# A change to a kernel

A Trainium2 kernel in Tile for eight cores. Each change is traced through the code before it is run; then its result is given, and at the end why.

## The reference

~~~python
import numpy as np
import jax
import jax.numpy as jnp
def _softmax(x, axis=-1):
    return jax.nn.softmax(x, axis=axis)
def _gelu(x):
    return jax.nn.gelu(x, approximate=True)
def _silu(x):
    return jax.nn.silu(x)
def _sigmoid(x):
    return jax.nn.sigmoid(x)
def _layernorm(x, axis=-1, eps=1e-05):
    m = jnp.mean(x, axis=axis, keepdims=True)
    v = jnp.var(x, axis=axis, keepdims=True)
    return (x - m) / jnp.sqrt(v + eps)
def _scatter_add(tgt, idx, src, axis=0):
    return tgt.at[idx].add(src)
def _segment_sum(src, seg, n):
    return jax.ops.segment_sum(src, seg, n)
kernel_name = 'mk_adaln_d1_jaxref_r8_9ac680'
def setup_float32(seed: int=0):
    np.random.seed(seed)
    _w = jnp.asarray
    def _L0_attn_setup():
        import jax, jax.numpy as jnp
        import numpy as np
        B, S, D = (1, 512, 128)
        H, W = (16, 64)
        HD = D // H
        key = jax.random.key(0)
        k1, k2, k3 = jax.random.split(key, 3)
        x = jax.random.normal(k1, (B, S, D), dtype=jnp.float32)
        w_qkv = jax.random.normal(k2, (D, 3 * D), dtype=jnp.float32) * 0.02
        w_out = jax.random.normal(k3, (D, D), dtype=jnp.float32) * 0.02
        return {'x': x, 'w_qkv': w_qkv, 'w_out': w_out}
    _L0_attn_in = _L0_attn_setup()
    def _L0_ffn_setup():
        import jax, jax.numpy as jnp
        import numpy as np
        DIM = 128
        HID = 352
        E = 8
        TOPK = 2
        B, S = (4, 128)
        key = jax.random.key(0)
        k_x, k_g, k1, k2, k3 = jax.random.split(key, 5)
        scale_d = 1.0 / np.sqrt(DIM)
        scale_h = 1.0 / np.sqrt(HID)
        return {'x': jax.random.normal(k_x, (B, S, DIM), dtype=jnp.float32), 'Wg': jax.random.normal(k_g, (E, DIM), dtype=jnp.float32) * scale_d, 'W1': jax.random.normal(k1, (E, HID, DIM), dtype=jnp.float32) * scale_d, 'W3': jax.random.normal(k3, (E, HID, DIM), dtype=jnp.float32) * scale_d, 'W2': jax.random.normal(k2, (E, DIM, HID), dtype=jnp.float32) * scale_h}
    _L0_ffn_in = _L0_ffn_setup()
    _L0_c = _w((lambda *s: np.random.randn(*s).astype(np.float32) * 0.05)(8, 128))
    _L0_wmod = _w((lambda *s: np.random.randn(*s).astype(np.float32) * 0.05)(128, 6 * 128) * 128 ** (-0.5))
    _d = {'L0_attn_x': _L0_attn_in['x'], 'L0_attn_w_qkv': _L0_attn_in['w_qkv'], 'L0_attn_w_out': _L0_attn_in['w_out'], 'L0_ffn_Wg': _L0_ffn_in['Wg'], 'L0_ffn_W1': _L0_ffn_in['W1'], 'L0_ffn_W3': _L0_ffn_in['W3'], 'L0_ffn_W2': _L0_ffn_in['W2'], 'L0_c': _L0_c, 'L0_wmod': _L0_wmod}
    _x0 = _d['L0_attn_x']
    _d['L0_attn_x'] = jax.random.normal(jax.random.fold_in(jax.random.key(0), 1), (8, 256, 128), dtype=_x0.dtype)
    del _x0
    return _d
def reference_float32(L0_attn_x, L0_attn_w_qkv, L0_attn_w_out, L0_ffn_Wg, L0_ffn_W1, L0_ffn_W3, L0_ffn_W2, L0_c, L0_wmod):
    def _L0_attn_ref(x, w_qkv, w_out):
        import jax, jax.numpy as jnp
        import numpy as np
        B, S, D = (1, 512, 128)
        H, W = (16, 64)
        HD = D // H
        b, s, d = x.shape
        qkv = x @ w_qkv
        q, k, v = jnp.split(qkv, 3, axis=-1)
        to_heads = lambda t: t.reshape(b, s, H, HD).transpose(0, 2, 1, 3)
        q, k, v = map(to_heads, (q, k, v))
        C = s // W
        qc = q.reshape(b, H, C, W, HD)
        kc = k.reshape(b, H, C, W, HD)
        vc = v.reshape(b, H, C, W, HD)
        zero = jnp.zeros_like(kc[:, :, :1])
        k_prev = jnp.concatenate([zero, kc[:, :, :-1]], axis=2)
        v_prev = jnp.concatenate([jnp.zeros_like(vc[:, :, :1]), vc[:, :, :-1]], axis=2)
        kcat = jnp.concatenate([k_prev, kc], axis=3)
        vcat = jnp.concatenate([v_prev, vc], axis=3)
        scores = jnp.einsum('bhcqd,bhckd->bhcqk', qc, kcat) / HD ** 0.5
        wq = jnp.arange(W)
        jk = jnp.arange(2 * W)
        ci = jnp.arange(C)
        causal = wq[:, None] + W >= jk[None, :]
        valid = ci[:, None, None] * W + jk[None, None, :] - W >= 0
        mask = causal[None] & valid
        scores = jnp.where(mask[None, None], scores, -jnp.inf)
        attn = jax.nn.softmax(scores, axis=-1)
        out = jnp.einsum('bhcqk,bhckd->bhcqd', attn, vcat)
        out = out.reshape(b, H, s, HD).transpose(0, 2, 1, 3).reshape(b, s, d)
        return out @ w_out
    def _L0_ffn_ref(x, Wg, W1, W3, W2):
        import jax, jax.numpy as jnp
        import numpy as np
        DIM = 128
        HID = 352
        E = 8
        TOPK = 2
        B, S = (4, 128)
        Bsz, Ssz, D = x.shape
        xt = x.reshape(Bsz * Ssz, D)
        scores = xt @ Wg.T
        top_vals, top_idx = jax.lax.top_k(scores, TOPK)
        weights = jax.nn.softmax(top_vals, axis=-1)
        h1 = jnp.einsum('td,ehd->teh', xt, W1)
        h3 = jnp.einsum('td,ehd->teh', xt, W3)
        expert_out = jnp.einsum('teh,edh->ted', jax.nn.silu(h1) * h3, W2)
        idx = top_idx[:, :, None]
        sel = jnp.take_along_axis(expert_out, idx, axis=1)
        out = jnp.sum(sel * weights[:, :, None], axis=1)
        return out.reshape(Bsz, Ssz, D)
    x = L0_attn_x
    mod = (_silu(L0_c) @ L0_wmod).reshape(L0_c.shape[0], 6, 1, -1)
    sa, ca, ga, sb, cb, gb = (mod[:, 0], mod[:, 1], mod[:, 2], mod[:, 3], mod[:, 4], mod[:, 5])
    ga = (2 * (ga >= 0) - 1) * jnp.maximum(jnp.abs(ga), 0.25)
    gb = (2 * (gb >= 0) - 1) * jnp.maximum(jnp.abs(gb), 0.25)
    h = _layernorm(x, axis=-1) * (1 + ca) + sa
    x = x + ga * _L0_attn_ref(h, L0_attn_w_qkv, L0_attn_w_out)
    h = _layernorm(x, axis=-1) * (1 + cb) + sb
    x = x + gb * _L0_ffn_ref(h, L0_ffn_Wg, L0_ffn_W1, L0_ffn_W3, L0_ffn_W2)
    return x
_drawn_inputs = setup_float32
def setup_float32(seed=0):
    import zlib
    import numpy as np
    out = dict(_drawn_inputs(seed))
    spreads = {}
    factors = {'L0_attn_w_qkv': 8.0, 'L0_attn_w_out': 8.0}
    for name, (base, spread) in spreads.items():
        noise = np.random.default_rng([zlib.crc32(name.encode()), seed]).standard_normal(out[name].shape)
        drawn = base * np.exp(spread * noise) if base else spread * noise
        out[name] = jnp.asarray(drawn.astype(out[name].dtype))
    for name, factor in factors.items():
        out[name] = (out[name] * factor).astype(out[name].dtype)
    return out
def setup_inputs():
    return {k: jnp.asarray(v).astype(jnp.bfloat16) for k, v in setup_float32(0).items()}
def reference(**inputs):
    out = reference_float32(**{k: v.astype(jnp.float32) for k, v in inputs.items()})
    return jax.tree.map(lambda v: v.astype(jnp.bfloat16), out)
~~~

## The kernel

This version passes the check below.

~~~python
import concourse.bass as bass
import concourse.tile as tile
from concourse import mybir
BF = mybir.dt.bfloat16
F32 = mybir.dt.float32
ALU = mybir.AluOpType
AF = mybir.ActivationFunctionType
ET = mybir.EngineType
SH = ("core_a", "core_b", "hbm")
NEG = -1e30
def input_shard_spec():
    return {
        "L0_attn_x": (SH, None, None),
        "L0_c": (SH, None),
        "L0_ffn_W1": (SH, None, None),
        "L0_ffn_W3": (SH, None, None),
        "L0_ffn_W2": (SH, None, None),
    }
def kernel(tc, ins, outs):
    with tc.sbuf_pool(name="sb", bufs=1) as sb, \
         tc.tile_pool(name="ps", bufs=1, space=bass.MemoryType.PSUM) as pp:
        with tc.manual_schedule(engines={ET.PE, ET.Activation, ET.DVE, ET.Pool}):
            emit(tc, sb, pp, ins, outs[0])
def emit(tc, sb, pp, ins, out_d):
    nc = tc.nc
    V, S, G, T = nc.vector, nc.scalar, nc.gpsimd, nc.tensor
    x_d, c_d, wmod_d = ins["L0_attn_x"], ins["L0_c"], ins["L0_wmod"]
    wqkv_d, wout_d, wg_d = ins["L0_attn_w_qkv"], ins["L0_attn_w_out"], ins["L0_ffn_Wg"]
    w1_d, w3_d, w2_d = ins["L0_ffn_W1"], ins["L0_ffn_W3"], ins["L0_ffn_W2"]
    GRP = [list(range(8))]
    def bank(name, dt=F32):
        n = 512 if dt == F32 else 1024
        return pp.tile([128, n], dt, name=name, tag="b", bufs=7)
    def st(shape, dt, name):
        return sb.tile(shape, dt, name=name)
    x = st([128, 2, 128], BF, "x")
    nc.sync.dma_start(out=x[:], in_=x_d[0].rearrange("(t p) d -> p t d", p=128))
    wqkv = st([128, 384], BF, "wqkv")
    nc.scalar.dma_start(out=wqkv[:], in_=wqkv_d[:, :])
    ccol = st([128, 1], BF, "ccol")
    nc.sync.dma_start(out=ccol[:], in_=c_d[:, :].rearrange("o p -> p o"))
    wmod = st([128, 768], BF, "wmod")
    nc.scalar.dma_start(out=wmod[:], in_=wmod_d[:, :])
    S.preload_act_table_set("natural_log_exp_and_others")
    zb = st([128, 256], BF, "zb")
    V.memset(zb[:], 0.0)
    junk = pp.tile([128, 512], F32, name="junk", tag="junk", bufs=1)
    def warm(n):
        for _ in range(n):
            T.matmul(junk[:, 0:256], lhsT=zb[:, 0:128], rhs=zb[:], start=True, stop=True)
    w1r = st([128, 3, 128], BF, "w1r")
    w3r = st([128, 3, 128], BF, "w3r")
    w2r = st([128, 384], BF, "w2r")
    for wr_, wd in ((w1r, w1_d), (w3r, w3_d)):
        V.memset(wr_[96:128], 0.0)
        nc.sync.dma_start(out=wr_[0:117], in_=wd[0, 0:351].rearrange("(p c) d -> p c d", c=3))
    V.memset(w2r[:, 352:384], 0.0)
    nc.sync.dma_start(out=w2r[:, 0:352], in_=w2_d[0])
    for wr_, wd in ((w1r, w1_d), (w3r, w3_d)):
        nc.sync.dma_start(out=wr_[117:118, 0, :], in_=wd[0, 351:352])
    wout = st([128, 128], BF, "wout")
    nc.sync.dma_start(out=wout[:], in_=wout_d[:, :])
    wgr = st([8, 128], BF, "wgr")
    nc.sync.dma_start(out=wgr[:], in_=wg_d[:, :])
    eps = st([128, 1], F32, "eps")
    V.memset(eps[:], 1e-5)
    ident = st([128, 128], BF, "ident")
    V.memset(ident[:], 0.0)
    G.affine_select(out=ident[:], in_=ident[:], compare_op=ALU.not_equal, fill=1.0, base=0,
                    pattern=[[-1, 128]], channel_multiplier=1)
    mk = st([128, 2, 64], BF, "mk")
    V.memset(mk[:], 0.0)
    G.affine_select(out=mk[64:128], in_=mk[64:128], compare_op=ALU.is_ge, fill=NEG, base=0,
                    pattern=[[0, 2], [1, 64]], channel_multiplier=-1)
    mk0 = st([128, 2, 64], BF, "mk0")
    G.tensor_copy(out=mk0[:], in_=mk[:])
    G.memset(mk0[0:64, 0, :], NEG)
    wqv = st([128, 4, 4, 32], BF, "wqv")
    V.memset(wqv[:], 0.0)
    for j in range(4):
        G.tensor_copy(out=wqv[:, j, :, 8 * j:8 * j + 8],
                      in_=wqkv[:, 0:128].rearrange("p (g k) -> p g k", k=32)[:, :, 8 * j:8 * j + 8])
    hT = st([128, 320], BF, "hT")
    V.memset(hT[:, 0:64], 0.0)
    kT = st([128, 320], BF, "kT")
    V.memset(kT[:, 0:64], 0.0)
    om = st([128, 4, 32], BF, "om")
    V.memset(om[:], 0.0)
    for j in range(4):
        V.memset(om[:, j, 8 * j:8 * j + 8], 1.0)
    mhalf = st([128, 1], F32, "mhalf")
    V.memset(mhalf[:], -0.5)
    vm = st([128, 4, 4, 4, 32], BF, "vm")
    G.memset(vm[:, 0:2], 0.0)
    G.memset(vm[:, 2:4], 0.0)
    warm(10)
    st1 = st([128, 2, 6], F32, "st1")
    mv1 = st([128, 2, 2], F32, "mv1")
    xn1 = st([128, 2, 128], BF, "xn1")
    ec = st([128, 1], F32, "ec")
    e1 = st([128, 1], F32, "e1")
    er = st([128, 1], F32, "er")
    sc = st([128, 128], BF, "sc")
    l1 = st([128, 2], F32, "l1")
    r1 = st([128, 2], F32, "r1")
    S.activation(ec[:], ccol[:], AF.Exp, scale=-1.0)
    V.bn_stats(out=st1[:, 0, :], in_=x[:, 0, :])
    V.bn_stats(out=st1[:, 1, :], in_=x[:, 1, :])
    V.bn_aggr(out=mv1[:, 0, :], in_=st1[:, 0, :])
    V.bn_aggr(out=mv1[:, 1, :], in_=st1[:, 1, :])
    S.activation(l1[:], mv1[:, :, 1], AF.Ln, bias=eps[:])
    S.activation(r1[:], l1[:], AF.Exp, scale=-0.5)
    V.tensor_scalar(out=e1[:], in0=ec[:], scalar1=1.0, scalar2=None, op0=ALU.add)
    V.reciprocal(out=er[:], in_=e1[:])
    V.tensor_tensor(out=sc[:], in0=ccol[:, 0:1].to_broadcast([128, 128]), in1=er[:, 0:1].to_broadcast([128, 128]),
                    op=ALU.mult)
    mps = bank("mps")
    mcol = st([128, 4], F32, "mcol")
    for k, j in enumerate((0, 1, 3, 4)):
        T.matmul(mps[:, k:k + 1], lhsT=wmod[:, 128 * j:128 * j + 128], rhs=sc[:, 0:1], start=True, stop=True)
    xt = bank("xt", BF)
    for t in range(2):
        V.tensor_scalar(out=xn1[:, t, :], in0=x[:, t, :], scalar1=mv1[:, t, 0:1], scalar2=r1[:, t:t + 1],
                        op0=ALU.subtract, op1=ALU.mult)
        T.transpose(xt[:, 128 * t:128 * t + 128], xn1[:, t, :], ident[:])
        if t == 0:
            S.copy(mcol[:, 0:4:2], mps[:, 0:4:2])
            S.activation(mcol[:, 1:4:2], mps[:, 1:4:2], AF.Identity, bias=1.0)
    for t in range(2):
        V.tensor_scalar(out=hT[:, 64 + 128 * t:192 + 128 * t], in0=xt[:, 128 * t:128 * t + 128], scalar1=mcol[:, 1:2],
                        scalar2=mcol[:, 0:1], op0=ALU.mult, op1=ALU.add)
    qv = st([128, 4, 256], BF, "qv")
    def qk(t):
        cs = slice(64 + 128 * t, 192 + 128 * t)
        kps = bank("kps")
        T.matmul(kps[:, 0:128], lhsT=wqkv[:, 128:256], rhs=hT[:, cs], start=True, stop=True)
        qps = bank("qps")
        for j in range(4):
            T.matmul(qps[:, 128 * j:128 * j + 128], lhsT=wqv[:, j].rearrange("p g k -> p (g k)"), rhs=hT[:, cs],
                     start=True, stop=True)
        qs = qps[:].rearrange("p (j w) -> p j w", j=4)
        qd = qv[:, :, 128 * t:128 * t + 128]
        if t == 0:
            S.copy(kT[:, cs], kps[:, 0:128])
            V.tensor_copy(out=qd[:, 0:2], in_=qs[:, 0:2])
            S.copy(qd[:, 2:4], qs[:, 2:4])
        else:
            V.tensor_copy(out=kT[:, cs], in_=kps[:, 0:128])
            V.tensor_copy(out=qd, in_=qs)
    pt = st([128, 2, 4, 2, 4, 64], BF, "pt")
    qv4 = qv[:].rearrange("p j (c w) -> p j c w", w=64)
    atT = st([128, 2, 128], BF, "atT")
    rec = st([128, 2, 128], F32, "rec")
    SP = {}
    def masks(p):
        m = mk0 if p == 0 else mk
        SP[p] = [bank("sp%d" % g) for g in range(4)]
        for g in range(4):
            T.matmul(SP[p][g][:].rearrange("p (c j w) -> p c j w", c=2, j=4), lhsT=ident[:],
                     rhs=m[:].unsqueeze(2).to_broadcast([128, 2, 4, 64]), start=True, stop=False,
                     skip_group_check=True)
    def scores(p):
        for ci in range(2):
            c = 2 * p + ci
            for g in range(4):
                r = slice(32 * g, 32 * g + 32)
                T.matmul(SP[p][g][:, 256 * ci:256 * ci + 256].rearrange("p (j w) -> p j w", j=4),
                         lhsT=kT[r, 64 * c:64 * c + 128], rhs=qv4[r, :, c, :], start=False, stop=True,
                         skip_group_check=True)
    def exps(p, gs):
        for g in gs:
            S.activation(pt[:, p, g].rearrange("p c j w -> p (c j w)"), SP[p][g][:], AF.Exp, scale=8.0 ** -0.5)
    def attend(p):
        av = bank("av")
        for j in range(4):
            for g in range(4):
                T.matmul(av[32 * g:32 * g + 32, 128:256].rearrange("p (c w) -> p c w", c=2), lhsT=om[:, j, :],
                         rhs=pt[:, p, g, :, j, :], start=(j == 0), stop=(j == 3), skip_group_check=True,
                         tile_position=(0, 32 * g))
        for ci in range(2):
            for j in range(4):
                for g in range(4):
                    T.matmul(av[32 * g:32 * g + 32, 64 * ci:64 * ci + 64], lhsT=vm[:, 2 * p + ci, j, g, :],
                             rhs=pt[:, p, g, ci, j, :], start=(j == 0), stop=(j == 3), skip_group_check=True,
                             tile_position=(0, 32 * g))
        return av
    x1 = st([128, 2, 128], F32, "x1")
    xn2 = st([128, 2, 128], BF, "xn2")
    h2T = st([128, 2, 128], BF, "h2T")
    xw = st([128, 2, 8, 128], BF, "xw")
    sm = [st([128, 64], F32, "sm%d" % t) for t in range(2)]
    wr = st([128, 2, 8], BF, "wr")
    lnd = st([128, 128], F32, "lnd")
    def norm_out(t, av):
        if t == 0:
            S.activation(lnd[:], av[:, 128:256], AF.Ln)
            S.activation(rec[:, t, :], lnd[:], AF.Exp, scale=-1.0)
        else:
            V.reciprocal(out=rec[:, t, :], in_=av[:, 128:256])
        V.tensor_tensor(out=atT[:, t, :], in0=av[:, 0:128], in1=rec[:, t, :], op=ALU.mult)
        op = bank("op")
        T.matmul(op[:, 0:128], lhsT=atT[:, t, :], rhs=woutg[:], start=True, stop=True)
        return op
    def ln2_a(t, op):
        s = sm[t]
        V.tensor_tensor(out=x1[:, t, :], in0=op[:, 0:128], in1=x[:, t, :], op=ALU.add)
        V.bn_stats(out=s[:, 0:6], in_=x1[:, t, :])
        V.bn_aggr(out=s[:, 8:10], in_=s[:, 0:6])
        if t == 0:
            S.activation(s[:, 10:11], s[:, 9:10], AF.Ln, bias=eps[:])
            S.activation(s[:, 11:12], s[:, 10:11], AF.Exp, scale=-0.5)
        else:
            V.tensor_scalar(out=s[:, 10:11], in0=s[:, 9:10], scalar1=1e-5, scalar2=None, op0=ALU.add)
            G.tensor_tensor(out=s[:, 11:12], in0=s[:, 10:11], in1=mhalf[:], op=ALU.pow)
    def ln2_b(t):
        s = sm[t]
        V.tensor_scalar(out=xn2[:, t, :], in0=x1[:, t, :], scalar1=s[:, 8:9], scalar2=s[:, 11:12],
                        op0=ALU.subtract, op1=ALU.mult)
        xp = bank("xp", BF)
        T.transpose(xp[:, 0:128], xn2[:, t, :], ident[:])
        V.tensor_scalar(out=h2T[:, t, :], in0=xp[:, 0:128], scalar1=mcol[:, 3:4], scalar2=mcol[:, 2:3],
                        op0=ALU.mult, op1=ALU.add)
    def route_a(t):
        s = sm[t]
        rp = bank("rp")
        T.matmul(rp[:, 0:8], lhsT=h2T[:, t, :], rhs=wgT[:], start=True, stop=True)
        V.max(out=s[:, 16:24], in_=rp[:, 0:8])
        V.tensor_scalar(out=s[:, 24:25], in0=s[:, 16:17], scalar1=s[:, 17:18], scalar2=-0.5, op0=ALU.add, op1=ALU.mult)
        S.activation(s[:, 32:40], rp[:, 0:8], AF.Tanh, bias=s[:, 24:25])
        V.tensor_scalar(out=s[:, 40:48], in0=rp[:, 0:8], scalar1=s[:, 17:18], scalar2=0.5, op0=ALU.is_ge, op1=ALU.mult)
        V.scalar_tensor_tensor(out=wr[:, t, :], in0=s[:, 32:40], scalar=1.0, in1=s[:, 40:48], op0=ALU.add, op1=ALU.mult)
    def route_b(t, i):
        wp = bank("wp")
        for k in range(4):
            T.matmul(wp[:, 128 * k:128 * k + 128], lhsT=wr[:, t, 4 * i + k:4 * i + k + 1].to_broadcast([128, 128]),
                     rhs=ident[:], start=True, stop=True)
        V.tensor_tensor(out=xw[:, t, 4 * i:4 * i + 4, :], in0=wp[:].rearrange("p (e t) -> p e t", e=4),
                        in1=h2T[:, t, :].unsqueeze(1).to_broadcast([128, 4, 128]), op=ALU.mult)
    s1 = st([128, 2, 3, 8, 128], BF, "s1")
    gt = st([128, 2, 3, 8, 128], BF, "gt")
    wall = st([128, 3, 8, 384], BF, "wall")
    wloc = st([128, 3, 384], BF, "wloc")
    def flat(a):
        return a.rearrange("p a b -> p (a b)")
    def h1_stage(t, i, hf):
        h1 = bank("h1")
        for k in range(4):
            T.matmul(h1[:, 128 * k:128 * k + 128], lhsT=wall[:, i, 4 * hf + k, 0:128], rhs=h2T[:, t, :],
                     start=True, stop=True)
        S.activation(flat(s1[:, t, i, 4 * hf:4 * hf + 4, :]), h1[:], AF.Silu)
    def h3_stage(t, i, hf):
        h3 = bank("h3")
        for k in range(4):
            T.matmul(h3[:, 128 * k:128 * k + 128], lhsT=wall[:, i, 4 * hf + k, 128:256], rhs=xw[:, t, 4 * hf + k, :],
                     start=True, stop=True)
        V.tensor_tensor(out=flat(gt[:, t, i, 4 * hf:4 * hf + 4, :]), in0=h3[:],
                        in1=flat(s1[:, t, i, 4 * hf:4 * hf + 4, :]), op=ALU.mult)
    def y_stage(t, i, hf, y):
        for k in range(4):
            e = 4 * hf + k
            T.matmul(y[:, 0:128], lhsT=gt[:, t, i, e, :], rhs=wall[:, i, e, 256:384],
                     start=(i == 0 and e == 0), stop=(i == 2 and e == 7))
    ob = st([128, 2, 128], BF, "ob")
    yg = st([128, 2, 128], F32, "yg")
    allo = [st([128, 8, 128], BF, "allo%d" % t) for t in range(2)]
    units = [(i, hf) for i in range(3) for hf in range(2)]
    def finish(t, y):
        V.scalar_tensor_tensor(out=yg[:, t, :], in0=y[:, 0:128], scalar=4.0, in1=gab[:, 128:256],
                               op0=ALU.mult, op1=ALU.mult)
        V.tensor_tensor(out=ob[:, t, :], in0=yg[:, t, :], in1=x1[:, t, :], op=ALU.add)
        with tc.collective(replica_groups=GRP, shared_outs=[allo[t][:]], sems=1) as cc:
            cc.remote_dma_broadcast_einops(flat(allo[t][:]), ob[:, t, :], remote_sem=cc.sems[0],
                                           repeat="R (a b) f -> S (R a) (b f)", sizes={"a": 16, "b": 8})
            cc.wait_inc(cc.sems[0], 16, acquire=[allo[t][:]])
        nc.sync.dma_start(out=out_d[:, 128 * t:128 * t + 128, :].rearrange("r (a b) d -> r a (b d)", a=16),
                          in_=flat(allo[t][:]))
    masks(0)
    qk(0)
    scores(0)
    qk(1)
    exps(0, range(4))
    vps = bank("vps")
    for c in range(4):
        T.matmul(vps[:, 128 * c:128 * c + 128], lhsT=hT[:, 64 * c:64 * c + 128], rhs=wqkv[:, 256:384],
                 start=True, stop=True)
    vsrc = vps[:].rearrange("p (c g k) -> p c g k", g=4, k=32)
    for j in range(4):
        V.tensor_copy(out=vm[:, :, j, :, 8 * j:8 * j + 8], in_=vsrc[:, :, :, 8 * j:8 * j + 8])
    w2v = w2r[:].rearrange("p (k c) -> p c k", c=3)
    for i in range(3):
        wt = bank("wt", BF)
        T.transpose(wt[:, 0:128], w1r[:, i, :], ident[:])
        T.transpose(wt[:, 128:256], w3r[:, i, :], ident[:])
        T.transpose(wt[:, 256:384], w2v[:, i, :], ident[:])
        V.tensor_copy(out=wloc[:, i, :], in_=wt[:, 0:384])
    with tc.collective(replica_groups=GRP, shared_outs=[wall[:]], sems=3) as cc:
        for i in range(3):
            cc.remote_dma_broadcast_einops(wall[:, i], wloc[:, i], remote_sem=cc.sems[i], repeat="R p f -> S p R f")
        for i in range(3):
            cc.wait_inc(cc.sems[i], 16, acquire=[wall[:, i]])
    masks(1)
    scores(1)
    exps(1, range(2))
    gps = bank("gps")
    T.matmul(gps[:, 0:128], lhsT=sc[:], rhs=wmod[:, 256:384], start=True, stop=True)
    T.matmul(gps[:, 128:256], lhsT=sc[:], rhs=wmod[:, 640:768], start=True, stop=True)
    sg = st([128, 256], F32, "sg")
    ab = st([128, 256], F32, "ab")
    gab = st([128, 256], F32, "gab")
    V.tensor_scalar(out=sg[:], in0=gps[:, 0:256], scalar1=0.0, scalar2=0.5, op0=ALU.is_ge, op1=ALU.subtract)
    V.tensor_tensor(out=ab[:], in0=gps[:, 0:256], in1=sg[:], op=ALU.mult)
    V.scalar_tensor_tensor(out=gab[:], in0=ab[:], scalar=0.125, in1=sg[:], op0=ALU.max, op1=ALU.mult)
    woutg = st([128, 128], BF, "woutg")
    V.scalar_tensor_tensor(out=woutg[:], in0=wout[:], scalar=4.0, in1=gab[:, 0:128], op0=ALU.mult, op1=ALU.mult)
    wgt_ps = bank("wgt_ps", BF)
    T.transpose(wgt_ps[:, 0:8], wgr[:], ident[0:8, 0:8])
    wgT = st([128, 8], BF, "wgT")
    V.tensor_copy(out=wgT[:], in_=wgt_ps[:, 0:8])
    av0 = attend(0)
    op0 = norm_out(0, av0)
    exps(1, range(2, 4))
    ln2_a(0, op0)
    av1 = attend(1)
    S.preload_act_table_set("silu_and_others")
    ln2_b(0)
    route_a(0)
    h1_stage(0, *units[0])
    h1_stage(0, *units[1])
    route_b(0, 0)
    route_b(0, 1)
    op1 = norm_out(1, av1)
    h1_stage(0, *units[2])
    y0 = bank("y0")
    h3_stage(0, *units[0])
    h1_stage(0, *units[3])
    h3_stage(0, *units[1])
    y_stage(0, *units[0], y0)
    ln2_a(1, op1)
    h1_stage(0, *units[4])
    h3_stage(0, *units[2])
    y_stage(0, *units[1], y0)
    ln2_b(1)
    h1_stage(0, *units[5])
    h3_stage(0, *units[3])
    y_stage(0, *units[2], y0)
    route_a(1)
    h1_stage(1, *units[0])
    h3_stage(0, *units[4])
    y_stage(0, *units[3], y0)
    route_b(1, 0)
    h1_stage(1, *units[1])
    h3_stage(0, *units[5])
    y_stage(0, *units[4], y0)
    route_b(1, 1)
    h1_stage(1, *units[2])
    y_stage(0, *units[5], y0)
    y1 = bank("y1")
    h3_stage(1, *units[0])
    finish(0, y0)
    for u in range(1, 6):
        if u + 2 < 6:
            h1_stage(1, *units[u + 2])
        h3_stage(1, *units[u])
        y_stage(1, *units[u - 1], y1)
    y_stage(1, *units[5], y1)
    finish(1, y1)
~~~

## The check

Each version is built for the chip and then run in the instruction-level simulator with its race detector on. The run must end, and the outputs must be finite and agree with the reference within bounds. A version can fail by a data race, a semaphore race, a deadlock, NaN or inf, wrong values, a read of memory that it has not written, or a refusal by the build. The simulator fills memory that was never written with NaN and refuses most reads of bytes that still belong to an earlier tile. Tile gives a tile its slot at its first write; tiles of one tag take their slots in the order in which the code first writes them, while other ready work may be reordered; a deadlock over slots is found when the kernel is built.

## Change 1, to the kernel above

~~~diff
--- before.py
+++ after.py
@@ -28,26 +28,34 @@
     wqkv_d, wout_d, wg_d = ins["L0_attn_w_qkv"], ins["L0_attn_w_out"], ins["L0_ffn_Wg"]
     w1_d, w3_d, w2_d = ins["L0_ffn_W1"], ins["L0_ffn_W3"], ins["L0_ffn_W2"]
     GRP = [list(range(8))]
-    def bank(name, dt=F32):
-        n = 512 if dt == F32 else 1024
-        return pp.tile([128, n], dt, name=name, tag="b", bufs=7)
+    def bank(tag, name, dt=F32):
+        return pp.tile([128, 512 if dt == F32 else 1024], dt, name=name, tag=tag, bufs=1)
     def st(shape, dt, name):
         return sb.tile(shape, dt, name=name)
+    def flat(a):
+        return a.rearrange("p a b -> p (a b)")
+    S.preload_act_table_set("natural_log_exp_and_others")
     x = st([128, 2, 128], BF, "x")
     nc.sync.dma_start(out=x[:], in_=x_d[0].rearrange("(t p) d -> p t d", p=128))
-    wqkv = st([128, 384], BF, "wqkv")
-    nc.scalar.dma_start(out=wqkv[:], in_=wqkv_d[:, :])
     ccol = st([128, 1], BF, "ccol")
     nc.sync.dma_start(out=ccol[:], in_=c_d[:, :].rearrange("o p -> p o"))
     wmod = st([128, 768], BF, "wmod")
-    nc.scalar.dma_start(out=wmod[:], in_=wmod_d[:, :])
-    S.preload_act_table_set("natural_log_exp_and_others")
+    nc.sync.dma_start(out=wmod[:], in_=wmod_d[:, :])
+    wqkv = st([128, 384], BF, "wqkv")
+    nc.scalar.dma_start(out=wqkv[:], in_=wqkv_d[:, :])
     zb = st([128, 256], BF, "zb")
     V.memset(zb[:], 0.0)
-    junk = pp.tile([128, 512], F32, name="junk", tag="junk", bufs=1)
-    def warm(n):
-        for _ in range(n):
-            T.matmul(junk[:, 0:256], lhsT=zb[:, 0:128], rhs=zb[:], start=True, stop=True)
+    ident = st([128, 128], BF, "ident")
+    V.memset(ident[:], 0.0)
+    G.affine_select(out=ident[:], in_=ident[:], compare_op=ALU.not_equal, fill=1.0, base=0,
+                    pattern=[[-1, 128]], channel_multiplier=1)
+    mk = st([128, 2, 64], BF, "mk")
+    V.memset(mk[:], 0.0)
+    G.affine_select(out=mk[64:128], in_=mk[64:128], compare_op=ALU.is_ge, fill=NEG, base=0,
+                    pattern=[[0, 2], [1, 64]], channel_multiplier=-1)
+    mk0 = st([128, 2, 64], BF, "mk0")
+    G.tensor_copy(out=mk0[:], in_=mk[:])
+    G.memset(mk0[0:64, 0, :], NEG)
     w1r = st([128, 3, 128], BF, "w1r")
     w3r = st([128, 3, 128], BF, "w3r")
     w2r = st([128, 384], BF, "w2r")
@@ -64,22 +72,8 @@
     nc.sync.dma_start(out=wgr[:], in_=wg_d[:, :])
     eps = st([128, 1], F32, "eps")
     V.memset(eps[:], 1e-5)
-    ident = st([128, 128], BF, "ident")
-    V.memset(ident[:], 0.0)
-    G.affine_select(out=ident[:], in_=ident[:], compare_op=ALU.not_equal, fill=1.0, base=0,
-                    pattern=[[-1, 128]], channel_multiplier=1)
-    mk = st([128, 2, 64], BF, "mk")
-    V.memset(mk[:], 0.0)
-    G.affine_select(out=mk[64:128], in_=mk[64:128], compare_op=ALU.is_ge, fill=NEG, base=0,
-                    pattern=[[0, 2], [1, 64]], channel_multiplier=-1)
-    mk0 = st([128, 2, 64], BF, "mk0")
-    G.tensor_copy(out=mk0[:], in_=mk[:])
-    G.memset(mk0[0:64, 0, :], NEG)
     wqv = st([128, 4, 4, 32], BF, "wqv")
     V.memset(wqv[:], 0.0)
-    for j in range(4):
-        G.tensor_copy(out=wqv[:, j, :, 8 * j:8 * j + 8],
-                      in_=wqkv[:, 0:128].rearrange("p (g k) -> p g k", k=32)[:, :, 8 * j:8 * j + 8])
     hT = st([128, 320], BF, "hT")
     V.memset(hT[:, 0:64], 0.0)
     kT = st([128, 320], BF, "kT")
@@ -91,146 +85,208 @@
     mhalf = st([128, 1], F32, "mhalf")
     V.memset(mhalf[:], -0.5)
     vm = st([128, 4, 4, 4, 32], BF, "vm")
-    G.memset(vm[:, 0:2], 0.0)
-    G.memset(vm[:, 2:4], 0.0)
-    warm(10)
+    junk = bank("H", "junk")
+    def warm(n, t=None):
+        t = t or junk
+        for _ in range(n):
+            T.matmul(t[:, 0:256], lhsT=zb[:, 0:128], rhs=zb[:], start=True, stop=True)
+    pt = st([128, 2, 4, 2, 4, 64], BF, "pt")
+    SP = [[None] * 4, [None] * 4]
+    def mask(p, g, tag):
+        m = mk0 if p == 0 else mk
+        SP[p][g] = bank(tag, "sp%d" % g)
+        T.matmul(SP[p][g][:].rearrange("p (c j w) -> p c j w", c=2, j=4), lhsT=ident[:],
+                 rhs=m[:].unsqueeze(2).to_broadcast([128, 2, 4, 64]), start=True, stop=False,
+                 skip_group_check=True)
+    warm(8)
+    for g in range(4):
+        mask(0, g, "ABCD"[g])
     st1 = st([128, 2, 6], F32, "st1")
     mv1 = st([128, 2, 2], F32, "mv1")
     xn1 = st([128, 2, 128], BF, "xn1")
     ec = st([128, 1], F32, "ec")
     e1 = st([128, 1], F32, "e1")
     er = st([128, 1], F32, "er")
+    sc1 = st([128, 1], BF, "sc1")
     sc = st([128, 128], BF, "sc")
     l1 = st([128, 2], F32, "l1")
     r1 = st([128, 2], F32, "r1")
     S.activation(ec[:], ccol[:], AF.Exp, scale=-1.0)
-    V.bn_stats(out=st1[:, 0, :], in_=x[:, 0, :])
-    V.bn_stats(out=st1[:, 1, :], in_=x[:, 1, :])
-    V.bn_aggr(out=mv1[:, 0, :], in_=st1[:, 0, :])
-    V.bn_aggr(out=mv1[:, 1, :], in_=st1[:, 1, :])
-    S.activation(l1[:], mv1[:, :, 1], AF.Ln, bias=eps[:])
-    S.activation(r1[:], l1[:], AF.Exp, scale=-0.5)
     V.tensor_scalar(out=e1[:], in0=ec[:], scalar1=1.0, scalar2=None, op0=ALU.add)
+    for t in range(2):
+        V.bn_stats(out=st1[:, t, :], in_=x[:, t, :])
+        V.bn_aggr(out=mv1[:, t, :], in_=st1[:, t, :])
+        S.activation(l1[:, t:t + 1], mv1[:, t, 1:2], AF.Ln, bias=eps[:])
+        S.activation(r1[:, t:t + 1], l1[:, t:t + 1], AF.Exp, scale=-0.5)
     V.reciprocal(out=er[:], in_=e1[:])
-    V.tensor_tensor(out=sc[:], in0=ccol[:, 0:1].to_broadcast([128, 128]), in1=er[:, 0:1].to_broadcast([128, 128]),
-                    op=ALU.mult)
-    mps = bank("mps")
+    V.tensor_tensor(out=sc1[:], in0=ccol[:], in1=er[:], op=ALU.mult)
+    mps = bank("G", "mps")
     mcol = st([128, 4], F32, "mcol")
-    for k, j in enumerate((0, 1, 3, 4)):
-        T.matmul(mps[:, k:k + 1], lhsT=wmod[:, 128 * j:128 * j + 128], rhs=sc[:, 0:1], start=True, stop=True)
-    xt = bank("xt", BF)
+    for k, j in enumerate((0, 3, 1, 4)):
+        T.matmul(mps[:, k:k + 1], lhsT=wmod[:, 128 * j:128 * j + 128], rhs=sc1[:], start=True, stop=True)
+    xt = bank("E", "xt", BF)
     for t in range(2):
         V.tensor_scalar(out=xn1[:, t, :], in0=x[:, t, :], scalar1=mv1[:, t, 0:1], scalar2=r1[:, t:t + 1],
                         op0=ALU.subtract, op1=ALU.mult)
         T.transpose(xt[:, 128 * t:128 * t + 128], xn1[:, t, :], ident[:])
-        if t == 0:
-            S.copy(mcol[:, 0:4:2], mps[:, 0:4:2])
-            S.activation(mcol[:, 1:4:2], mps[:, 1:4:2], AF.Identity, bias=1.0)
-    for t in range(2):
-        V.tensor_scalar(out=hT[:, 64 + 128 * t:192 + 128 * t], in0=xt[:, 128 * t:128 * t + 128], scalar1=mcol[:, 1:2],
-                        scalar2=mcol[:, 0:1], op0=ALU.mult, op1=ALU.add)
+    S.copy(mcol[:, 0:2], mps[:, 0:2])
+    S.activation(mcol[:, 2:4], mps[:, 2:4], AF.Identity, bias=1.0)
+    V.tensor_scalar(out=hT[:, 64:192], in0=xt[:, 0:128], scalar1=mcol[:, 2:3], scalar2=mcol[:, 0:1],
+                    op0=ALU.mult, op1=ALU.add)
+    S.activation(hT[:, 192:320], xt[:, 128:256], AF.Identity, scale=mcol[:, 2:3], bias=mcol[:, 0:1])
+    for j in range(4):
+        G.tensor_copy(out=wqv[:, j, :, 8 * j:8 * j + 8],
+                      in_=wqkv[:, 0:128].rearrange("p (g k) -> p g k", k=32)[:, :, 8 * j:8 * j + 8])
+    G.tensor_tensor(out=sc[:], in0=ccol[:, 0:1].to_broadcast([128, 128]), in1=er[:, 0:1].to_broadcast([128, 128]),
+                    op=ALU.mult)
+    G.memset(vm[:, 0:2], 0.0)
+    G.memset(vm[:, 2:4], 0.0)
     qv = st([128, 4, 256], BF, "qv")
-    def qk(t):
+    wloc = st([128, 3, 384], BF, "wloc")
+    wall = st([128, 3, 8, 384], BF, "wall")
+    w2v = w2r[:].rearrange("p (k c) -> p c k", c=3)
+    wt01 = bank("F", "wt01", BF)
+    def wt(i, o):
+        T.transpose(o[:, 0:128], w1r[:, i, :], ident[:])
+        T.transpose(o[:, 128:256], w3r[:, i, :], ident[:])
+        T.transpose(o[:, 256:384], w2v[:, i, :], ident[:])
+    kps = bank("H", "kps")
+    def kq(t, qps):
         cs = slice(64 + 128 * t, 192 + 128 * t)
-        kps = bank("kps")
-        T.matmul(kps[:, 0:128], lhsT=wqkv[:, 128:256], rhs=hT[:, cs], start=True, stop=True)
-        qps = bank("qps")
+        T.matmul(kps[:, 128 * t:128 * t + 128], lhsT=wqkv[:, 128:256], rhs=hT[:, cs], start=True, stop=True)
         for j in range(4):
             T.matmul(qps[:, 128 * j:128 * j + 128], lhsT=wqv[:, j].rearrange("p g k -> p (g k)"), rhs=hT[:, cs],
                      start=True, stop=True)
-        qs = qps[:].rearrange("p (j w) -> p j w", j=4)
-        qd = qv[:, :, 128 * t:128 * t + 128]
-        if t == 0:
-            S.copy(kT[:, cs], kps[:, 0:128])
-            V.tensor_copy(out=qd[:, 0:2], in_=qs[:, 0:2])
-            S.copy(qd[:, 2:4], qs[:, 2:4])
-        else:
-            V.tensor_copy(out=kT[:, cs], in_=kps[:, 0:128])
-            V.tensor_copy(out=qd, in_=qs)
-    pt = st([128, 2, 4, 2, 4, 64], BF, "pt")
+    wt(1, wt01[:, 0:384])
+    wt(2, wt01[:, 384:768])
+    qps0 = bank("G", "qps0")
+    kq(0, qps0)
+    wt(0, xt[:, 256:640])
+    V.tensor_copy(out=wloc[:, 1, :], in_=wt01[:, 0:384])
+    S.copy(kT[:, 64:192], kps[:, 0:128])
+    V.tensor_copy(out=qv[:, 0:2, 0:128], in_=qps0[:, 0:256].rearrange("p (j w) -> p j w", j=2))
+    S.copy(qv[:, 2:4, 0:128], qps0[:, 256:512].rearrange("p (j w) -> p j w", j=2))
+    V.tensor_copy(out=wloc[:, 2, :], in_=wt01[:, 384:768])
+    qps1 = bank("F", "qps1")
+    kq(1, qps1)
+    S.copy(kT[:, 192:320], kps[:, 128:256])
+    V.tensor_copy(out=wloc[:, 0, :], in_=xt[:, 256:640])
+    CH = (1, 2, 0)
+    with tc.collective(replica_groups=GRP, shared_outs=[wall[:]], sems=3) as cc:
+        for k, i in enumerate(CH):
+            cc.remote_dma_broadcast_einops(wall[:, i], wloc[:, i], remote_sem=cc.sems[k], repeat="R p f -> S p R f")
+        for k, i in enumerate(CH):
+            cc.wait_inc(cc.sems[k], 16, acquire=[wall[:, i]])
     qv4 = qv[:].rearrange("p j (c w) -> p j c w", w=64)
     atT = st([128, 2, 128], BF, "atT")
     rec = st([128, 2, 128], F32, "rec")
-    SP = {}
-    def masks(p):
-        m = mk0 if p == 0 else mk
-        SP[p] = [bank("sp%d" % g) for g in range(4)]
-        for g in range(4):
-            T.matmul(SP[p][g][:].rearrange("p (c j w) -> p c j w", c=2, j=4), lhsT=ident[:],
-                     rhs=m[:].unsqueeze(2).to_broadcast([128, 2, 4, 64]), start=True, stop=False,
-                     skip_group_check=True)
-    def scores(p):
+    def scores(p, gs):
         for ci in range(2):
             c = 2 * p + ci
-            for g in range(4):
+            for g in gs:
                 r = slice(32 * g, 32 * g + 32)
                 T.matmul(SP[p][g][:, 256 * ci:256 * ci + 256].rearrange("p (j w) -> p j w", j=4),
                          lhsT=kT[r, 64 * c:64 * c + 128], rhs=qv4[r, :, c, :], start=False, stop=True,
                          skip_group_check=True)
-    def exps(p, gs):
-        for g in gs:
-            S.activation(pt[:, p, g].rearrange("p c j w -> p (c j w)"), SP[p][g][:], AF.Exp, scale=8.0 ** -0.5)
-    def attend(p):
-        av = bank("av")
+    def exps(p, g):
+        S.activation(pt[:, p, g].rearrange("p c j w -> p (c j w)"), SP[p][g][:], AF.Exp, scale=8.0 ** -0.5)
+    def attend(p, av, gs):
         for j in range(4):
-            for g in range(4):
+            for g in gs:
                 T.matmul(av[32 * g:32 * g + 32, 128:256].rearrange("p (c w) -> p c w", c=2), lhsT=om[:, j, :],
                          rhs=pt[:, p, g, :, j, :], start=(j == 0), stop=(j == 3), skip_group_check=True,
                          tile_position=(0, 32 * g))
         for ci in range(2):
             for j in range(4):
-                for g in range(4):
+                for g in gs:
                     T.matmul(av[32 * g:32 * g + 32, 64 * ci:64 * ci + 64], lhsT=vm[:, 2 * p + ci, j, g, :],
                              rhs=pt[:, p, g, ci, j, :], start=(j == 0), stop=(j == 3), skip_group_check=True,
                              tile_position=(0, 32 * g))
-        return av
-    x1 = st([128, 2, 128], F32, "x1")
+    scores(0, range(4))
+    for g in range(4):
+        exps(0, g)
+    vps = bank("E", "vps")
+    for c in range(4):
+        T.matmul(vps[:, 128 * c:128 * c + 128], lhsT=hT[:, 64 * c:64 * c + 128], rhs=wqkv[:, 256:384],
+                 start=True, stop=True)
+    vsrc = vps[:].rearrange("p (c g k) -> p c g k", g=4, k=32)
+    for j in range(4):
+        V.tensor_copy(out=vm[:, :, j, :, 8 * j:8 * j + 8], in_=vsrc[:, :, :, 8 * j:8 * j + 8])
+    V.tensor_copy(out=qv[:, :, 128:256], in_=qps1[:].rearrange("p (j w) -> p j w", j=4))
+    mask(1, 0, "G")
+    mask(1, 1, "H")
+    gps = bank("F", "gps")
+    T.matmul(gps[:, 0:128], lhsT=sc[:], rhs=wmod[:, 256:384], start=True, stop=True)
+    T.matmul(gps[:, 128:256], lhsT=sc[:], rhs=wmod[:, 640:768], start=True, stop=True)
+    sg = st([128, 256], F32, "sg")
+    ab = st([128, 256], F32, "ab")
+    gab = st([128, 256], F32, "gab")
+    gb = st([128, 128], BF, "gb")
+    woutg = st([128, 128], BF, "woutg")
+    wgT = st([128, 8], BF, "wgT")
+    V.tensor_scalar(out=sg[:], in0=gps[:, 0:256], scalar1=0.0, scalar2=0.5, op0=ALU.is_ge, op1=ALU.subtract)
+    V.tensor_tensor(out=ab[:], in0=gps[:, 0:256], in1=sg[:], op=ALU.mult)
+    V.scalar_tensor_tensor(out=gab[:], in0=ab[:], scalar=0.125, in1=sg[:], op0=ALU.max, op1=ALU.mult)
+    V.scalar_tensor_tensor(out=woutg[:], in0=wout[:], scalar=4.0, in1=gab[:, 0:128], op0=ALU.mult, op1=ALU.mult)
+    G.tensor_scalar(out=gb[:], in0=gab[:, 128:256], scalar1=4.0, scalar2=None, op0=ALU.mult)
+    scores(1, (0, 1))
+    mask(1, 2, "A")
+    mask(1, 3, "B")
+    scores(1, (2, 3))
+    wgt_ps = bank("F", "wgt_ps", BF)
+    T.transpose(wgt_ps[:, 0:8], wgr[:], ident[0:8, 0:8])
+    av0 = bank("E", "av0")
+    attend(0, av0, range(4))
+    for g in range(4):
+        exps(1, g)
     xn2 = st([128, 2, 128], BF, "xn2")
     h2T = st([128, 2, 128], BF, "h2T")
     xw = st([128, 2, 8, 128], BF, "xw")
     sm = [st([128, 64], F32, "sm%d" % t) for t in range(2)]
     wr = st([128, 2, 8], BF, "wr")
     lnd = st([128, 128], F32, "lnd")
-    def norm_out(t, av):
+    Y = [None, None]
+    def out_proj(t, av, tag):
         if t == 0:
+            V.reciprocal(out=rec[:, t, :], in_=av[:, 128:256])
+        else:
             S.activation(lnd[:], av[:, 128:256], AF.Ln)
             S.activation(rec[:, t, :], lnd[:], AF.Exp, scale=-1.0)
-        else:
-            V.reciprocal(out=rec[:, t, :], in_=av[:, 128:256])
         V.tensor_tensor(out=atT[:, t, :], in0=av[:, 0:128], in1=rec[:, t, :], op=ALU.mult)
-        op = bank("op")
-        T.matmul(op[:, 0:128], lhsT=atT[:, t, :], rhs=woutg[:], start=True, stop=True)
-        return op
-    def ln2_a(t, op):
+        Y[t] = bank(tag, "y%d" % t)
+        T.matmul(Y[t][:, 0:128], lhsT=ident[:], rhs=x[:, t, :], start=True, stop=False, skip_group_check=True)
+        T.matmul(Y[t][:, 0:128], lhsT=atT[:, t, :], rhs=woutg[:], start=False, stop=True, skip_group_check=True)
+    def ln2_stats(t):
         s = sm[t]
-        V.tensor_tensor(out=x1[:, t, :], in0=op[:, 0:128], in1=x[:, t, :], op=ALU.add)
-        V.bn_stats(out=s[:, 0:6], in_=x1[:, t, :])
+        V.bn_stats(out=s[:, 0:6], in_=Y[t][:, 0:128])
         V.bn_aggr(out=s[:, 8:10], in_=s[:, 0:6])
         if t == 0:
             S.activation(s[:, 10:11], s[:, 9:10], AF.Ln, bias=eps[:])
             S.activation(s[:, 11:12], s[:, 10:11], AF.Exp, scale=-0.5)
         else:
-            V.tensor_scalar(out=s[:, 10:11], in0=s[:, 9:10], scalar1=1e-5, scalar2=None, op0=ALU.add)
+            G.tensor_tensor(out=s[:, 10:11], in0=s[:, 9:10], in1=eps[:], op=ALU.add)
             G.tensor_tensor(out=s[:, 11:12], in0=s[:, 10:11], in1=mhalf[:], op=ALU.pow)
-    def ln2_b(t):
+    def ln2_apply(t, tag):
         s = sm[t]
-        V.tensor_scalar(out=xn2[:, t, :], in0=x1[:, t, :], scalar1=s[:, 8:9], scalar2=s[:, 11:12],
+        V.tensor_scalar(out=xn2[:, t, :], in0=Y[t][:, 0:128], scalar1=s[:, 8:9], scalar2=s[:, 11:12],
                         op0=ALU.subtract, op1=ALU.mult)
-        xp = bank("xp", BF)
+        xp = bank(tag, "xp", BF)
         T.transpose(xp[:, 0:128], xn2[:, t, :], ident[:])
-        V.tensor_scalar(out=h2T[:, t, :], in0=xp[:, 0:128], scalar1=mcol[:, 3:4], scalar2=mcol[:, 2:3],
+        V.tensor_scalar(out=h2T[:, t, :], in0=xp[:, 0:128], scalar1=mcol[:, 3:4], scalar2=mcol[:, 1:2],
                         op0=ALU.mult, op1=ALU.add)
-    def route_a(t):
+    def route(t, tag):
         s = sm[t]
-        rp = bank("rp")
+        rp = bank(tag, "rp")
         T.matmul(rp[:, 0:8], lhsT=h2T[:, t, :], rhs=wgT[:], start=True, stop=True)
         V.max(out=s[:, 16:24], in_=rp[:, 0:8])
-        V.tensor_scalar(out=s[:, 24:25], in0=s[:, 16:17], scalar1=s[:, 17:18], scalar2=-0.5, op0=ALU.add, op1=ALU.mult)
-        S.activation(s[:, 32:40], rp[:, 0:8], AF.Tanh, bias=s[:, 24:25])
+        S.activation(s[:, 24:25], s[:, 17:18], AF.Tanh, scale=-1.0, bias=s[:, 16:17])
         V.tensor_scalar(out=s[:, 40:48], in0=rp[:, 0:8], scalar1=s[:, 17:18], scalar2=0.5, op0=ALU.is_ge, op1=ALU.mult)
-        V.scalar_tensor_tensor(out=wr[:, t, :], in0=s[:, 32:40], scalar=1.0, in1=s[:, 40:48], op0=ALU.add, op1=ALU.mult)
-    def route_b(t, i):
-        wp = bank("wp")
+        V.scalar_tensor_tensor(out=s[:, 32:40], in0=rp[:, 0:8], scalar=s[:, 16:17], in1=s[:, 40:48], op0=ALU.is_ge,
+                               op1=ALU.subtract)
+        V.scalar_tensor_tensor(out=wr[:, t, :], in0=s[:, 32:40], scalar=s[:, 24:25], in1=s[:, 40:48], op0=ALU.mult,
+                               op1=ALU.add)
+    def weigh(t, i, tag):
+        wp = bank(tag, "wp")
         for k in range(4):
             T.matmul(wp[:, 128 * k:128 * k + 128], lhsT=wr[:, t, 4 * i + k:4 * i + k + 1].to_broadcast([128, 128]),
                      rhs=ident[:], start=True, stop=True)
@@ -238,129 +294,76 @@
                         in1=h2T[:, t, :].unsqueeze(1).to_broadcast([128, 4, 128]), op=ALU.mult)
     s1 = st([128, 2, 3, 8, 128], BF, "s1")
     gt = st([128, 2, 3, 8, 128], BF, "gt")
-    wall = st([128, 3, 8, 384], BF, "wall")
-    wloc = st([128, 3, 384], BF, "wloc")
-    def flat(a):
-        return a.rearrange("p a b -> p (a b)")
-    def h1_stage(t, i, hf):
-        h1 = bank("h1")
+    w2g = st([128, 3, 8, 128], BF, "w2g")
+    def scale_w2(i):
+        G.tensor_tensor(out=w2g[:, i], in0=wall[:, i, :, 256:384], in1=gb[:].unsqueeze(1).to_broadcast([128, 8, 128]),
+                        op=ALU.mult)
+    def h1_stage(t, i, hf, tag):
+        h1 = bank(tag, "h1")
         for k in range(4):
             T.matmul(h1[:, 128 * k:128 * k + 128], lhsT=wall[:, i, 4 * hf + k, 0:128], rhs=h2T[:, t, :],
                      start=True, stop=True)
         S.activation(flat(s1[:, t, i, 4 * hf:4 * hf + 4, :]), h1[:], AF.Silu)
-    def h3_stage(t, i, hf):
-        h3 = bank("h3")
+    def h3_stage(t, i, hf, tag):
+        h3 = bank(tag, "h3")
         for k in range(4):
             T.matmul(h3[:, 128 * k:128 * k + 128], lhsT=wall[:, i, 4 * hf + k, 128:256], rhs=xw[:, t, 4 * hf + k, :],
                      start=True, stop=True)
         V.tensor_tensor(out=flat(gt[:, t, i, 4 * hf:4 * hf + 4, :]), in0=h3[:],
                         in1=flat(s1[:, t, i, 4 * hf:4 * hf + 4, :]), op=ALU.mult)
-    def y_stage(t, i, hf, y):
+    def y_stage(t, i, hf):
         for k in range(4):
             e = 4 * hf + k
-            T.matmul(y[:, 0:128], lhsT=gt[:, t, i, e, :], rhs=wall[:, i, e, 256:384],
-                     start=(i == 0 and e == 0), stop=(i == 2 and e == 7))
+            T.matmul(Y[t][:, 0:128], lhsT=gt[:, t, i, e, :], rhs=w2g[:, i, e, :], start=False, stop=True,
+                     skip_group_check=True)
     ob = st([128, 2, 128], BF, "ob")
-    yg = st([128, 2, 128], F32, "yg")
     allo = [st([128, 8, 128], BF, "allo%d" % t) for t in range(2)]
-    units = [(i, hf) for i in range(3) for hf in range(2)]
-    def finish(t, y):
-        V.scalar_tensor_tensor(out=yg[:, t, :], in0=y[:, 0:128], scalar=4.0, in1=gab[:, 128:256],
-                               op0=ALU.mult, op1=ALU.mult)
-        V.tensor_tensor(out=ob[:, t, :], in0=yg[:, t, :], in1=x1[:, t, :], op=ALU.add)
+    units = [(i, hf) for i in CH for hf in range(2)]
+    def finish(t):
+        V.tensor_copy(out=ob[:, t, :], in_=Y[t][:, 0:128])
         with tc.collective(replica_groups=GRP, shared_outs=[allo[t][:]], sems=1) as cc:
             cc.remote_dma_broadcast_einops(flat(allo[t][:]), ob[:, t, :], remote_sem=cc.sems[0],
                                            repeat="R (a b) f -> S (R a) (b f)", sizes={"a": 16, "b": 8})
             cc.wait_inc(cc.sems[0], 16, acquire=[allo[t][:]])
         nc.sync.dma_start(out=out_d[:, 128 * t:128 * t + 128, :].rearrange("r (a b) d -> r a (b d)", a=16),
                           in_=flat(allo[t][:]))
-    masks(0)
-    qk(0)
-    scores(0)
-    qk(1)
-    exps(0, range(4))
-    vps = bank("vps")
-    for c in range(4):
-        T.matmul(vps[:, 128 * c:128 * c + 128], lhsT=hT[:, 64 * c:64 * c + 128], rhs=wqkv[:, 256:384],
-                 start=True, stop=True)
-    vsrc = vps[:].rearrange("p (c g k) -> p c g k", g=4, k=32)
-    for j in range(4):
-        V.tensor_copy(out=vm[:, :, j, :, 8 * j:8 * j + 8], in_=vsrc[:, :, :, 8 * j:8 * j + 8])
-    w2v = w2r[:].rearrange("p (k c) -> p c k", c=3)
-    for i in range(3):
-        wt = bank("wt", BF)
-        T.transpose(wt[:, 0:128], w1r[:, i, :], ident[:])
-        T.transpose(wt[:, 128:256], w3r[:, i, :], ident[:])
-        T.transpose(wt[:, 256:384], w2v[:, i, :], ident[:])
-        V.tensor_copy(out=wloc[:, i, :], in_=wt[:, 0:384])
-    with tc.collective(replica_groups=GRP, shared_outs=[wall[:]], sems=3) as cc:
-        for i in range(3):
-            cc.remote_dma_broadcast_einops(wall[:, i], wloc[:, i], remote_sem=cc.sems[i], repeat="R p f -> S p R f")
-        for i in range(3):
-            cc.wait_inc(cc.sems[i], 16, acquire=[wall[:, i]])
-    masks(1)
-    scores(1)
-    exps(1, range(2))
-    gps = bank("gps")
-    T.matmul(gps[:, 0:128], lhsT=sc[:], rhs=wmod[:, 256:384], start=True, stop=True)
-    T.matmul(gps[:, 128:256], lhsT=sc[:], rhs=wmod[:, 640:768], start=True, stop=True)
-    sg = st([128, 256], F32, "sg")
-    ab = st([128, 256], F32, "ab")
-    gab = st([128, 256], F32, "gab")
-    V.tensor_scalar(out=sg[:], in0=gps[:, 0:256], scalar1=0.0, scalar2=0.5, op0=ALU.is_ge, op1=ALU.subtract)
-    V.tensor_tensor(out=ab[:], in0=gps[:, 0:256], in1=sg[:], op=ALU.mult)
-    V.scalar_tensor_tensor(out=gab[:], in0=ab[:], scalar=0.125, in1=sg[:], op0=ALU.max, op1=ALU.mult)
-    woutg = st([128, 128], BF, "woutg")
-    V.scalar_tensor_tensor(out=woutg[:], in0=wout[:], scalar=4.0, in1=gab[:, 0:128], op0=ALU.mult, op1=ALU.mult)
-    wgt_ps = bank("wgt_ps", BF)
-    T.transpose(wgt_ps[:, 0:8], wgr[:], ident[0:8, 0:8])
-    wgT = st([128, 8], BF, "wgT")
-    V.tensor_copy(out=wgT[:], in_=wgt_ps[:, 0:8])
-    av0 = attend(0)
-    op0 = norm_out(0, av0)
-    exps(1, range(2, 4))
-    ln2_a(0, op0)
-    av1 = attend(1)
+    scale_w2(CH[0])
+    out_proj(0, av0, "C")
+    V.tensor_scalar(out=wgT[:], in0=wgt_ps[:, 0:8], scalar1=0.5, scalar2=None, op0=ALU.mult)
+    ln2_stats(0)
+    scale_w2(CH[1])
+    av1 = bank("E", "av1")
+    attend(1, av1, range(4))
+    out_proj(1, av1, "D")
     S.preload_act_table_set("silu_and_others")
-    ln2_b(0)
-    route_a(0)
-    h1_stage(0, *units[0])
-    h1_stage(0, *units[1])
-    route_b(0, 0)
-    route_b(0, 1)
-    op1 = norm_out(1, av1)
-    h1_stage(0, *units[2])
-    y0 = bank("y0")
-    h3_stage(0, *units[0])
-    h1_stage(0, *units[3])
-    h3_stage(0, *units[1])
-    y_stage(0, *units[0], y0)
-    ln2_a(1, op1)
-    h1_stage(0, *units[4])
-    h3_stage(0, *units[2])
-    y_stage(0, *units[1], y0)
-    ln2_b(1)
-    h1_stage(0, *units[5])
-    h3_stage(0, *units[3])
-    y_stage(0, *units[2], y0)
-    route_a(1)
-    h1_stage(1, *units[0])
-    h3_stage(0, *units[4])
-    y_stage(0, *units[3], y0)
-    route_b(1, 0)
-    h1_stage(1, *units[1])
-    h3_stage(0, *units[5])
-    y_stage(0, *units[4], y0)
-    route_b(1, 1)
-    h1_stage(1, *units[2])
-    y_stage(0, *units[5], y0)
-    y1 = bank("y1")
-    h3_stage(1, *units[0])
-    finish(0, y0)
-    for u in range(1, 6):
-        if u + 2 < 6:
-            h1_stage(1, *units[u + 2])
-        h3_stage(1, *units[u])
-        y_stage(1, *units[u - 1], y1)
-    y_stage(1, *units[5], y1)
-    finish(1, y1)
+    ln2_apply(0, "F")
+    h1 = iter("GHABGHABGHABGHAB")
+    h3 = iter("EFEFEFEFEFEFEFEF")
+    U = [(t, i, hf) for t in range(2) for i, hf in units]
+    route(0, "G")
+    h1_stage(*U[0], "H")
+    h1_stage(*U[1], "A")
+    ln2_stats(1)
+    scale_w2(CH[2])
+    weigh(0, 0, "E")
+    h1_stage(*U[2], "B")
+    weigh(0, 1, "F")
+    ln2_apply(1, "G")
+    n1 = 3
+    HB = "GHAB"
+    for k in range(12):
+        if k == 1:
+            route(1, "G")
+        if k == 2:
+            weigh(1, 0, "G")
+        if k == 3:
+            weigh(1, 1, "G")
+        h3_stage(*U[k], "EF"[k % 2])
+        if k + 3 < 12:
+            h1_stage(*U[k + 3], "HAB"[(k + 3) % 3])
+        if k >= 1:
+            y_stage(*U[k - 1])
+        if k == 7:
+            finish(0)
+    y_stage(*U[11])
+    finish(1)
~~~

### Trace

1. Diff in order.
- `bank`: one tag "b" with 7 slots plus junk becomes tags A to H with `bufs=1`.
- Loads: `wmod` moves to the sync queue; `ident`, `mk` and `mk0` are built earlier; the `wqv` copies, `vm` memsets and `sc` move later on Pool.
- `mask(p,g,tag)` replaces `masks`; the first four run before layernorm 1.
- `sc1` is new; the `mcol` column order becomes (0,3,1,4); the second half of `hT` moves to ScalarE.
- Weight transposes go into `wt01` and `xt[:, 256:640]`; the chunk order is `CH=(1,2,0)`.
- `out_proj` puts x and the attention output in `Y[t]`; `x1` and `yg` disappear; `y_stage` accumulates onto `Y[t]` with `w2g`.
- `route` uses halved `wgT` and one tanh per token.
- A new tail loop has fixed tags.

2. Space. Each bank tile is 512×4 or 1024×2 = 2048 bytes, one bank. Eight tags at one slot make 8 banks, the whole of PSUM by the Trainium skill's PSUM page; `junk` now lives in H. SBUF gains `w2g` (6144 bytes) and small tiles while losing `x1` and `yg`, so growth is small.

3. Can a one-slot tag deadlock? The sequences of first writes are:
- A: sp0, sp2 of p=1, then h1 units 1, 4, 7, 10.
- B: sp1, sp3 of p=1, h1 units 2, 5, 8, 11.
- C: sp2, `Y[0]`. D: sp3, `Y[1]`.
- E: `xt`, `vps`, `av0`, `av1`, wp, even h3.
- F: `wt01`, `qps1`, `gps`, `wgt_ps`, xp, wp, odd h3.
- G: `mps`, `qps0`, sp0 of p=1, rp, xp, rp, wp, wp.
- H: `junk`, `kps`, sp1 of p=1, h1 units 0, 3, 6, 9.

It is enough that every last read precedes, in program order, the next first write. The tight cases: `xt` is last read by `V.tensor_copy(out=wloc[:, 0, :], in_=xt[:, 256:640])`, printed before `vps`. `qps1` is last read by the copy to `qv[:, :, 128:256]`, printed just before `gps`. `wgt_ps` is read in the `wgT` line, before `ln2_apply(0, "F")`. `kps` is last read by `S.copy(kT[:, 192:320], ...)`, before `mask(1, 1, "H")`. No tile is touched after its successor starts.

4. Does an engine queue wait on something behind it? PE's `qps1` waits for `wloc[:, 2]` on VectorE; that copy waits only for `wt01`, and the copies ahead of it on `qps0`, all earlier on PE. VectorE's `qv` second-half copy follows the `vm` copies, which need `vps`, issued after `scores(0)`; those scores need only the first half of `qv`. `scores(1, ...)` comes after the copy. Pool's `scale_w2` waits for the broadcast, but everything feeding the sends (`wloc`, VectorE) lies before it and needs no later Pool work. Pool's pow for t=1 merely follows two `scale_w2` calls. No cycle appears.

5. Are the masks and weights written before use? `mask(0,g)` reads `ident` and `mk0`, both built in earlier lines. `warm` reads `zb` after its memset. `wqv` is zeroed by VectorE, then filled on Pool before `kq`. `vm` is memset on Pool before the VectorE copies. `sc` is written on Pool before `gps`. Every cross-engine edge is between Tile tiles, which are tracked.

6. Has the column reorder been carried through? k=0..3 give j=0,3,1,4, so `mcol` holds sa, sb, 1+ca, 1+cb. `hT` uses scale column 2 and bias column 0 on both engines; `h2T` uses 3 and 1. These match the reference.

7. Can clearing bits spoil a shared bank? In `xt`, `wt(0)` writes columns 256:640 while 0:256 feed `hT`; the PSUM page says a clear affects bits, not data, and transposes never accumulate here. In `kps`, t=1 starts a finished bank likewise. In `Y[t]` the ident·x matmul starts the group, setting bits on all 128 partitions of columns 0:128; `woutg` adds, and 24 later expert matmuls per token tile use `start=False`. No other tile enters C or D afterwards, so no clear intervenes, and the intermediate VectorE reads change no bit. The PSUM page permits a synchronised mid-group read; `ln2_apply(t)` is printed before the first `y_stage` of that t.

8. Is the routing algebra the same? `wgT` is halved, so `s[:, 24]` = tanh((m1−m2)/2) = T. `s[:, 40:48]` is 0.5 for the top two. `s[:, 32:40]` is 0.5 for the top, −0.5 for the second and 0 otherwise. `wr` becomes 0.5±0.5T, the two-way softmax. Scaling by 0.5 keeps the ranking and is exact in bf16.

9. Is the gate right? `gab` is the gate over 4; `gb` multiplies by 4, and `w2g[p,e,d]` = w2·gb[d]. Rows of `gb` are identical because `sc` broadcasts its column. `y_stage` then yields gb times the expert output, on top of x plus attention. The additional bf16 roundings are of relative size 2^-9. `scale_w2` for chunks 1, 2 and 0 precedes the `y_stage` using each.

10. Chunk order: sems[0..2] serve chunks 1,2,0 in both loops, matching send to wait. `units` runs over `CH`, so every chunk and half is visited once per t. Only chunk 0 holds row 351, loaded at partition 117 as before.

11. Tail by hand. k=0: h3 of U[0] in E, after wp(0,0) was read; h1 of U[3] in H. k=1: rp in G, h3 in F, h1 of U[4] in A, y of U[0]. k=3: second wp in G, h1 of U[6] uses `h2T[:, 1]`, written earlier. k=6: h3 of U[6] needs `xw` for t=1, done at k=2 and 3; y of U[5] completes `Y[0]`. k=7: `finish(0)`. k=11: y of U[10], then U[11], `finish(1)`. Twelve units, each once.

12. Operands. Pool touches only SBUF. No VectorE instruction has two PSUM tensor inputs: in `route`, `rp` is joined by SBUF `s`. Ln and Exp for t=1 precede the silu preload; ln2 for t=1 uses pow on Pool. Tanh and Silu follow the preload, as the earlier code had them.

13. Weighing: the riskiest new access is the long-lived accumulation in `Y[t]`, closed by the single `start=True` on ident·x and by tags C and D having no later tenant. Next is the one-slot tags, where each last read precedes the successor. No fault was met; the forecast is a pass, with residual doubt over the builder's treatment of the reopened group.

Verdict before the run: it passes the check (chance of passing: 84 in 100).

### Result

The version passed the check.

## Why change 1 passed

A near version gave wrong values:

~~~text
AssertionError: relative error 2.015826e-02 > 2e-2
assert 0.020158262288668776 < 0.02
~~~

From that version to this one:

~~~diff
--- before.py
+++ after.py
@@ -330,5 +330,5 @@
     scale_w2(CH[0])
     out_proj(0, av0, "C")
-    V.tensor_copy(out=wgT[:], in_=wgt_ps[:, 0:8])
+    V.tensor_scalar(out=wgT[:], in0=wgt_ps[:, 0:8], scalar1=0.5, scalar2=None, op0=ALU.mult)
     ln2_stats(0)
     scale_w2(CH[1])
~~~

The easiest place to break is the new top-2 weight. In `route`, `S.activation(s[:, 24:25], s[:, 17:18], AF.Tanh, scale=-1.0, bias=s[:, 16:17])` takes the tanh of the whole difference of the two best values in `rp`, and no later line halves its argument. The two-way softmax is 0.5 ± 0.5·tanh(d/2), d being the true logit gap. So the half has to come in through `rp`, and only the line that copies `wgT` with `scalar1=0.5` supplies it. Halving keeps the ranking that `V.max` and both `ALU.is_ge` comparisons use. The rule comes from the reference's softmax and this code.

The near version differs in that one line alone: `V.tensor_copy` leaves `wgT` unhalved. The weights then become 0.5 ± 0.5·tanh(d), a softmax of doubled logits. For d = 1 the top expert gets about 0.881 instead of 0.731. Both weights still sum to 1 and the choice of experts is the same, so the output stays finite and close: the message reports 2.015826e-02 against 2e-2.

The older kernel was right with a plain copy because its bias carried `scalar2=-0.5`, its `rp` was full size, and its tanh argument for the top entry was already d/2.

On a chip. No chip run of this version is shown, and a pass in the simulator leaves that open.

The trace in hindsight. Step 8 decided it: it derives tanh((m1−m2)/2) from the halved `wgT`, then 0.5, −0.5 and 0 in `s[:, 32:40]`, and arrives at 0.5±0.5T. That is exactly what the near version loses. Step 13 named the accumulation in `Y[t]` as the riskiest access; the near run broke at the router scale, which step 8 had already closed. The result settles, for the build and simulator, the doubt over "the builder's treatment of the reopened group", and that the one-slot tags do not deadlock. No step rested on left-out lines.

To carry over. When a rewritten softmax or tanh identity drops a factor such as `scalar2=-0.5`, find the line that now supplies it, even in a copy of another operand printed far away, and evaluate both weights by hand. A wrong factor here kept the sum of weights and the ranking, and missed the bound only narrowly.
